# A change to a kernel

A Trainium2 kernel in raw Bass. Each change is traced through the code before it is run; then its result is given, and at the end why.

## The inputs

From the reference program:

~~~python
kernel_name = 'mk_seq_postln_d2_jaxref_r4_d88a14'
~~~

The reference program's inputs, by name, type and shape:

~~~text
L0_attn_x: float32 [4, 2048, 256]
L0_attn_Wq: float32 [256, 256]
L0_attn_bq: float32 [256]
L0_attn_Wk: float32 [256, 256]
L0_attn_bk: float32 [256]
L0_attn_Wv: float32 [256, 256]
L0_attn_bv: float32 [256]
L0_attn_Wo: float32 [256, 256]
L0_attn_bo: float32 [256]
L0_attn_orf: float32 [64, 16]
L0_ffn_w_gate: float32 [704, 256]
L0_ffn_w_up: float32 [704, 256]
L0_ffn_w_down: float32 [256, 704]
L1_attn_wq: float32 [256, 256]
L1_attn_wk_a: float32 [64, 256]
L1_attn_wk_b: float32 [256, 64]
L1_attn_wv_a: float32 [64, 256]
L1_attn_wv_b: float32 [256, 64]
L1_attn_wo: float32 [256, 256]
L1_ffn_w_router: float32 [256, 8]
L1_ffn_wi: float32 [8, 256, 1024]
L1_ffn_wo: float32 [8, 1024, 256]
~~~

## The kernel

This version passes the check below. Parts that the changes do not touch are left out, as marked.

~~~python
from collections import Counter
from contextlib import ExitStack
from itertools import chain
import numpy as np
import concourse.bass as bass
from concourse import mybir
F32 = mybir.dt.float32
BF16 = mybir.dt.bfloat16
I32 = mybir.dt.int32
U32 = mybir.dt.uint32
ALU = mybir.AluOpType
ACT = mybir.ActivationFunctionType
AX = mybir.AxisListType.X
P = 128
NT = 64
D = 256
# ... lines 17 to 29 left out
def keys_order(b):
# ... lines 31 to 33 left out
    for C in range(4 * b, 4 * b + 4):
        ahead = made(C + 1) if C % 4 < 3 else []
        for j in range(4):
            n = 4 * C + j
            yield [("phi", n)] + [("kv", n - 2)] * (n % 16 > 1)
# ... lines 39 to 42 left out
    yield [("kv", 16 * b + 14)]
    yield [("kv", 16 * b + 15), ("kvs", b)]
    yield [("kvt", b)]
def queries_order(b, chunks, way):
    stats = None
    for c in chunks:
# ... lines 49 to 59 stand in the diff
        stats = C
    yield []
    yield [("ap0", C)]
def beside_queries(plan, b, keys, weights):
    behind = {"q": (0, 2), "nq": (2,), "pq": (0, 1, 0, 1), "num": (0, 2), "o": (0, 1)}
    for units in queries_order(b, range(4), 0):
        plan += units + next(weights, [])
        for name, C in (u[:2] for u in units if u[0] in behind):
# ... lines 68 to 173 left out
def make_plan():
    plan, prepared, ready, rows, bg = [], set(), set(), set(), []
# ... lines 176 to 209 left out
        units = next(mx, None)
        if units:
            plan.extend(units)
            rows.update(u[1:] for u in units if u[0] == "R2")
# ... lines 214 to 219 stand in the diff
        beside_queries(plan, b, k, w)
        together(plan, k)
        if b == 1:
            together(plan, w)
            plan.extend(("rl", C) for C in range(8, CH))
    together(plan, queries_order(3, (0, 2), 0), queries_order(3, (1, 3), 1), chain(inputs_order(0), inputs_order(1)))
    plan.append(("phase1",))
# ... lines 227 to 234 left out
    for T in range(-1, NT + 7):
# ... lines 236 to 259 left out
        if T in (6, 8, 10, 12):
# ... lines 261 to 325 left out
        for stages in (("ob", "oc"), ("od",), ("oe",), ("og",)):
# ... lines 327 to 348 left out
        self.eng, self.seen = eng, {}
    def wait_ge(self, sem, value):
        if self.seen.get(sem.name, 0) < value:
            self.eng.wait_ge(sem, value)
            self.seen[sem.name] = value
A_STAGES = ("S", "R1", "pt", "pa", "px", "pp", "pv")
D_STAGES = ("M", "fo", "r6", "r8", "im")
def program(nc, t, ctx):
    plan = make_plan()
    at, a_no, d_no = {}, {}, {}
    before = {s: {} for s in ("num", "o", "wt")}
# ... lines 360 to 362 left out
        at[step] = times[step[0]]
# ... lines 364 to 369 left out
    def sem(name):
        return ctx.enter_context(nc.semaphore(name))
    def dram(name, shape, dt=F32):
        return nc.dram_tensor(name, shape, dt, kind="Internal").ap()
    ps = ctx.enter_context(nc.psum_tensor("ps", [P, 4096], F32))
    bank = lambda i, n=1: ps[:, 512 * i:512 * (i + n)]
# ... lines 376 to 407 left out
    WT = {n: take(f"W{n}T", [P, 2, 256]) for n in "qkvo"}
    bqk = {n: take(f"b{n}", [P, 2]) for n in "qk"}
    bvo = {n: take(f"b{n}", [P, 256]) for n in "vo"}
    Wblk = take("Wblk", [P, 512])
    n8 = take("n8", [P, 8])
    nq = take("nq", [P, 2, 96])
# ... lines 414 to 421 left out
    va = [take(f"va{i}", [P, 4, 16, 32]) for i in range(2)]
    ns = [take(f"ns{i}", [P, 4, 16]) for i in range(2)]
    phi = [take(f"phi{i}", [P, 1024]) for i in range(3)]
    phq = [take(f"phq{i}", [P, 4, 512]) for i in range(2)]
    rB = take("rB", [P, 512])
# ... lines 427 to 429 left out
    aT = [take(f"aT{i}", [P, 2, 512]) for i in range(2)]
# ... lines 431 to 554 left out
    for e, o in enumerate((0, 8192, 24576, stack_at, 4096, 12288, 16384, 28672)):
        top[0] = o
        wi.append(take(f"wi_e{e}", [P, 2, 1024]))
        wo.append(take(f"wo_e{e}", [P, 8, 256]))
    eo = [dram(f"eo{g}", (SLOTS + 1, D)) for g in range(2)]
    x1d = dram("x1d", (8192, D))
    x2d = dram("x2d", (8192, D))
    qd = dram("qd", (4, 6, 256, 2048), BF16)
    kd = dram("kd", (4, 6, 256, 2048), BF16)
    vdr = dram("vdr", (4, 16, 4, P, P))
    rd = dram("rd", (4, 512))
    (pe_k, pe_v, pe_kn, pe_phi, pe_kv, pe_kvt, pe_q, pe_nq, pe_pq, pe_den, pe_num, pe_o, pe_wt, pe_tt, pe_up,
     pe_dn, pe_fold, pe_A, pe_D, pe_V, pe_xt, pe_eu, pe_ed) = (sem(n) for n in (
# ... lines 568 to 580 stand in the diff
     pool_ps, pool_R2, pool_at) = (sem(n) for n in (
        "pool_setup", "pool_res", "pool_k2", "pool_phi", "pool_q", "pool_pq", "pool_eps",
        "pool_eps1", "pool_rstd", "pool_shift", "dve_wr", "pool_qx", "pool_ps", "pool_R2", "pool_at"))
    (ld_ident, ld_k, ld_v, ld_n, ld_orf, ld_q, ld_o, ld_selq, ld_w, ld_l1, ld_l2, ld_xc, ld_eb, ld_route, ld_rows, ld_at, ld_pk, ld_den) = (
        sem(n) for n in ("ld_ident", "ld_k", "ld_v", "ld_n", "ld_orf", "ld_q", "ld_o", "ld_selq", "ld_w", "ld_l1",
                         "ld_l2", "ld_xc", "ld_eb", "ld_route", "ld_rows", "ld_at", "ld_pk", "ld_den"))
    st_clear, st_x1, st_x2, st_parts, st_rd = (sem(n) for n in ("st_clear", "st_x1", "st_x2", "st_parts", "st_rd"))
    ld_x = [sem(f"ld_x{i}") for i in range(8)]
    ld_xk, ld_xq, ld_qk, ld_gp = (
        [sem(f"{n}{i}") for i in range(2)]
        for n in ("ld_xk", "ld_xq", "ld_qk", "ld_gp"))
    st_vst = [sem(f"st_vst{i}") for i in range(3)]
    ld_qm = [sem(f"ld_qm{i}") for i in range(4)]
    ld_we = [sem(f"ld_we{i}") for i in range(8)]
    ld_gx, st_of, st_fin, pool_of, dve_iv, pe_yt, act_yt = (
        sem(n) for n in ("ld_gx", "st_of", "st_fin", "pool_of", "dve_iv", "pe_yt", "act_yt"))
    st_er = [sem(f"st_er{i}") for i in range(6)]
# ... lines 598 to 617 left out
    v_bank = lambda C, g: bank(5 + g if C < 4 else 0)
    def tensor_program(eng):
        w = Once(eng)
        def mm(out, a, b, start=True, stop=True, skip=False):
            return eng.matmul(out, a, b, start=start, stop=stop, skip_group_check=skip)
        def tr(out, a, n=P):
            return eng.transpose(out, a, ident[0:n, 0:n])
        def k(C, ht):
# ... lines 626 to 628 left out
            if C < 4:
                if ht and C:
                    w.wait_ge(act_kn, at["kn", C - 1])
# ... lines 632 to 635 left out
            elif C % 4:
                w.wait_ge(act_kn, at["kn", C - 1])
            else:
                w.wait_ge(dve_kvt, C // 4)
            mm(o, WT["k"][:, 0, ht * P:(ht + 1) * P], xk[i][:, 0, :], True, False)
# ... lines 641 to 652 stand in the diff
                for k in range(2):
                    d = mm(v_bank(C, g)[:, 256 * j:256 * j + 256], xk[i][:, k, (2 * g + j) * P:(2 * g + j + 1) * P], WT["v"][:, k, :], k == 0, k == 1)
            d.then_inc(pe_v, 1)
        def kn(C):
# ... lines 657 to 663 stand in the diff
            d.then_inc(pe_kn, 1)
        def phi_(n):
            C, j = divmod(n, 4)
            w.wait_ge(act_k, at["k", C, 1])
            w.wait_ge(dve_setup, 4)
            if n:
                w.wait_ge(dve_phi, n)
            for ht in range(2):
                d = mm(bank(1 + ht), kT[C % 2][:, ht, j * P:(j + 1) * P], Wblk)
            d.then_inc(pe_phi, 1)
# ... lines 674 to 680 stand in the diff
            for G in range(4):
                for k in range(4):
                    h = 8 * (G // 2) + 2 * k + G % 2
# ... lines 684 to 689 stand in the diff
            w.wait_ge(act_kn, at["kn", 4 * b + 3])
            tr(bank(0)[:, 0:P], kvS[:, 0:P])
            tr(bank(0)[:, P:2 * P], kvS[:, P:2 * P]).then_inc(pe_kvt, 1)
        def wt(m, a):
# ... lines 694 to 700 stand in the diff
                if m == 2:
                    d = tr(bank(7)[0:n, kt * P:(kt + 1) * P], wxn[:, kt * 704 + a * P:kt * 704 + a * P + n])
                else:
                    d = tr(bank(7)[:, kt * P:kt * P + n], wxn[0:n, a * 256 + kt * P:a * 256 + (kt + 1) * P], n)
            d.then_inc(pe_wt, 1)
        def q(C, ht):
            i, b4 = C % 2, way_of(C)["banks"][0]
# ... lines 708 to 711 left out
            elif former(C) is not None:
                w.wait_ge(dve_o, at["o", former(C), 1])
            elif C:
                w.wait_ge(dve_kvt, 4)
# ... lines 716 to 718 left out
            mm(bank(b4), WT["q"][:, 1, ht * P:(ht + 1) * P], xq_[i][:, 1, :], False, True).then_inc(pe_q, 1)
        def nq_(C):
            b4 = way_of(C)["banks"][0]
# ... lines 722 to 724 left out
            mm(bank(b4)[0:96, :], nq[:, 0, :], way_of(C)["q2"][:, 0, :], True, False)
            mm(bank(b4)[0:96, :], nq[:, 1, :], way_of(C)["q2"][:, 1, :], False, True).then_inc(pe_nq, 1)
        def pq(C, ht, g):
            i, (b4, b5, b7) = C % 2, way_of(C)["banks"]
# ... lines 729 to 735 stand in the diff
                w.wait_ge(act_pq, at["pq", former(C), 1, 1])
            else:
                w.wait_ge(dve_phi, 64 if C else 0)
            for k in range(2):
                p = 2 * g + k
                mm(bank(b5 + k), Wblk[:, P * p:P * p + P], qT[i][:, ht, :], True, False)
            w.wait_ge(dve_nq, 3 * at["nq", C])
            w.wait_ge(pool_setup, 6)
            for k in range(2):
                d = mm(bank(b5 + k), selq[0:96, 4 * ht + 2 * g + k, :], way_of(C)["stk"][0:96, :], False, True)
            d.then_inc(pe_pq, 1)
        def num(C, ht):
            b4, b5, b7 = way_of(C)["banks"]
            phq = way_of(C)["phq"]
            V, Dn = kvV[C // 4 % 2], kvD[C // 4 % 2]
# ... lines 751 to 768 stand in the diff
                d = mm(bank(b4)[32 * k:32 * k + 32, :], V[:, 4 * ht + k, :], phq[ht][:, k, :])
            d.then_inc(pe_num, 1)
# ... lines 771 to 778 stand in the diff
                for k in range(2):
                    T = 2 * g + j
                    d = mm(bank(bb)[:, 256 * j:256 * j + 256], aT[C % 2][:, k, T * P:(T + 1) * P], WT["o"][:, k, :], k == 0, k == 1)
            d.then_inc(pe_o, 1)
        def phase1():
            w.wait_ge(dve_o, 32)
            w.wait_ge(act_wt, 18)
        def fold(i):
# ... lines 787 to 791 left out
            elif i == 1:
                w.wait_ge(act_fold, 1)
                for o in range(2):
                    d = mm(bank(6)[0:64, P * o:P * o + P], wkb[:, o, :], rot[:, o, :])
            elif i == 2:
                w.wait_ge(ld_l2, 64)
                w.wait_ge(dve_vst, 4)
                w.wait_ge(act_fold, 2)
# ... lines 800 to 854 left out
        def for_act(*step):
            w.wait_ge(act_A, max(0, a_no[step] - (1 if beside_ffn(step) else 3)))
# ... lines 857 to 860 left out
        def pt(b, c, k):
# ... lines 862 to 864 left out
            else:
                w.wait_ge(act_norm, c + 1)
                w.wait_ge(act_fold, 3)
# ... lines 868 to 872 left out
        def pa(b, c):
            w.wait_ge(act_A, a_of("pt", b, c, 1))
# ... lines 875 to 877 left out
            mm(o, wkaT[:, 1, :], x2T[:, 1, :], False, True).then_inc(pe_A, 1)
        def px(b, c):
            w.wait_ge(act_A, a_of("pt", b, c, 1))
# ... lines 881 to 886 left out
        def pp(b, c, qk, ht):
            w.wait_ge(act_fold, 2)
# ... lines 889 to 892 left out
            else:
                w.wait_ge(act_A, a_of("pa", b, c))
                d = mm(o, wkR[0:64, ht * P:(ht + 1) * P], lat[0:64, :])
            d.then_inc(pe_A, 1)
        def pv(b, c, j):
            w.wait_ge(act_A, a_of("pa", b, c))
            o = for_act("pv", b, c, j)
            mm(o[:, 0:256], lat[64:128, j * P:(j + 1) * P], wvb[64:128, :]).then_inc(pe_A, 1)
# ... lines 901 to 912 left out
        def S(n, st, i):
# ... lines 914 to 918 left out
            mm(o, KS[0:98, s, kt * P:(kt + 1) * P], QS[0:98, s, qc * 512:(qc + 1) * 512]).then_inc(pe_A, 1)
        def V(n, st):
            x = at["V", n, st]
            qc, kt = divmod(st, 16)
            w.wait_ge(act_A, a_of("S", n, st, 3))
            if kt == 0 and at["c1", n, qc] > 1:
                w.wait_ge(act_Ob, at["c1", n, qc] - 1)
# ... lines 926 to 928 left out
        def fo(T):
            b, q4 = T // 16, T // 4 % 4
            w.wait_ge(ld_at, 64 * at["og", 4 * b + 3, q4])
            w.wait_ge(act_fold, 3)
# ... lines 933 to 936 left out
        def r6(g):
# ... lines 938 to 940 left out
            mm(o, trib[:, P:2 * P], M.rearrange("p a b c -> p (a b c)")).then_inc(pe_D, 1)
        def r8(g):
            o = for_dve("r8", g)
            mm(o, trib[:, 0:P], M.rearrange("p a b c -> p (a b c)")).then_inc(pe_D, 1)
        def phase3():
            w.wait_ge(act_Ob, 64)
            w.wait_ge(act_A, a_no["phase3",])
# ... lines 948 to 954 left out
        def xt(g, b):
            w.wait_ge(ld_gx, 160 * (g + 1))
            if at["xt", g, b] > 1:
                w.wait_ge(act_xt, at["xt", g, b] - 1)
# ... lines 959 to 961 left out
        def eu(g, e, n):
            i, fs, x = e % 2, ((0, 1, 2), (3, 4, 5), (6, 7))[n], at["eu", g, e, n]
            w.wait_ge(act_xt, at["xt", g, (160 * e + 159) // P])
            w.wait_ge(ld_we[e], 32)
            if x > 3:
                w.wait_ge(act_eu, x - 3)
# ... lines 968 to 973 left out
        def ed(g, e):
            w.wait_ge(act_eu, at["eu", g, e, 2])
            if at["ed", g, e] > 1:
                w.wait_ge(act_ed, at["ed", g, e] - 1)
            for k in range(2):
                for f in range(8):
                    d = mm(bank(4)[:, 160 * k:160 * k + 160], wo[e][:, f, k * P:(k + 1) * P], h3[e % 2][:, f, :], f == 0, f == 7)
            d.then_inc(pe_ed, 1)
        def yt(g, b):
            x = 10 * g + b
            w.wait_ge(act_ed, 8 * g + (P * b + P - 1) // 160 + 1)
            w.wait_ge(act_yt, x)
            c = P * (b % 5)
# ... lines 987 to 993 stand in the diff
        for step in plan:
            if step[0] in stages:
                stages[step[0]](*step[1:])
    def scalar_program(eng):
        w = Once(eng)
        def copy(out, a):
            return eng.activation(out, a, ACT.Copy, bias=0.0, scale=1.0)
        def k(C, ht):
            w.wait_ge(pe_k, at["k", C, ht])
            w.wait_ge(ld_k, 32)
# ... lines 1004 to 1009 stand in the diff
                w.wait_ge(dve_phi, 4 * (C - 1))
            copy(flat(ns[C % 2]), k_bank(C, 1)[:, 0:64]).then_inc(act_kn, 1)
        def phi_(n):
            w.wait_ge(dve_phi, n + 1)
            eng.activation(phi[n % 3], phi[n % 3], ACT.Exp, bias=0.0, scale=1.0).then_inc(act_phi, 1)
        def kvs(b):
            w.wait_ge(pe_kv, 16 * (b + 1))
            w.wait_ge(pe_kvt, b)
            copy(kvS, bank(3)[:, 0:256]).then_inc(act_kvs, 1)
        def magnitude(c, xn):
            return eng.activation(c, xn, ACT.Abs, bias=0.0, scale=RAISE)
        def wa(m):
# ... lines 1022 to 1024 left out
        def xa(G):
# ... lines 1026 to 1028 left out
        def ha(p):
            w.wait_ge(dve_qh, QH * p + 5)
            magnitude(hc, hn[p % 2]).then_inc(act_ha, 1)
        def wt(m, a):
            w.wait_ge(pe_wt, at["wt", m, a])
# ... lines 1034 to 1039 left out
        def q(C, ht):
            b4 = way_of(C)["banks"][0]
            w.wait_ge(pe_q, at["q", C, ht])
            w.wait_ge(ld_q, 32)
            if C > 1:
                w.wait_ge(pe_num, at["num", C - 2, 1])
            eng.activation(qT[C % 2][:, ht, :], bank(b4), ACT.Identity, bias=bqk["q"][:, ht:ht + 1], scale=1.0).then_inc(act_q, 1)
        def nq_(C):
            b4 = way_of(C)["banks"][0]
            w.wait_ge(pe_nq, at["nq", C])
            if former(C) is not None:
                w.wait_ge(pe_num, at["num", former(C), 1])
            else:
                w.wait_ge(pe_kv, 64 if C else 0)
            copy(way_of(C)["stk"][0:96, :], bank(b4)[0:96, :]).then_inc(act_nq, 1)
        def pq(C, ht, g):
            b5 = way_of(C)["banks"][1]
            w.wait_ge(pe_pq, at["pq", C, ht, g])
            if former(C) is not None:
                w.wait_ge(pe_num, at["num", former(C), ht])
            elif C:
                w.wait_ge(pe_kv, 64)
# ... lines 1062 to 1064 left out
        def fold(i):
            w.wait_ge(pe_fold, i + 1)
            if i == 0:
                copy(flat(wqR), bank(6)).then_inc(act_fold, 1)
            elif i == 1:
                copy(wkR[0:64, :], bank(6)[0:64, 0:256]).then_inc(act_fold, 1)
            elif i == 3:
                copy(wo1[:, :, 256:264], bank(6)[:, 0:16].rearrange("p (a b) -> p a b", a=2)).then_inc(act_fold, 1)
# ... lines 1073 to 1109 left out
        def pt(b, c, k):
# ... lines 1111 to 1113 left out
            copy(x2T[:, k, :], o).then_inc(act_A, 1)
        def pa(b, c):
# ... lines 1116 to 1118 left out
            copy(lat, o).then_inc(act_A, 1)
        def px(b, c):
            o = from_pe("px", b, c)
            T0 = 16 * b + 4 * c
            copy(L[:, T0:T0 + 4, :].rearrange("p a b -> p (a b)"), o[:, 0:32]).then_inc(act_A, 1)
        def pp(b, c, qk, ht):
            w.wait_ge(pool_ps, 4 * (at["ps", b, c, qk] - 1))
            o = from_pe("pp", b, c, qk, ht)
            copy(pres[:, ht, :], o).then_inc(act_A, 1)
        def pv(b, c, j):
# ... lines 1129 to 1132 left out
            copy(vst[i][:, :, 0:16], o[:, 0:256].rearrange("p (a b) -> p a b", a=16)).then_inc(act_A, 1)
        def R1(n, qc):
            w.wait_ge(ld_rows, 128 * (at["R1", n, qc] - 1))
            o = from_pe("R1", n, qc)
            copy(mres[0:16, :], o[0:16, 0:P]).then_inc(act_A, 1)
        def S(n, st, i):
# ... lines 1139 to 1142 left out
            eng.activation(Pb[(u - 1) % 9], o, ACT.Exp, bias=0.0, scale=0.25).then_inc(act_A, 1)
        def c1(n, qc):
# ... lines 1145 to 1147 left out
            copy(Ob, bank(3)).then_inc(act_Ob, 1)
        def r2(g):
            w.wait_ge(dve_r1, g + 1)
            eng.activation(pr, tmp, ACT.Exp, bias=0.0, scale=1.0).then_inc(act_r2, 1)
        def xt(g, b):
# ... lines 1153 to 1160 left out
            copy(xT[:, :, c:c + P], bank(0)[:, 0:256].rearrange("p (k t) -> p k t", k=2)).then_inc(act_xt, 1)
        def eu(g, e, n):
# ... lines 1163 to 1166 left out
            eng.activation(flat(h3[i][:, fs[0]:fs[1], :]), bank(1 + (x - 1) % 3)[:, 0:160 * (fs[1] - fs[0])], ACT.Relu,
                           bias=0.0, scale=1.0).then_inc(act_eu, 1)
        def ed(g, e):
# ... lines 1170 to 1174 left out
            copy(yT[:, :, c:c + 160], bank(4)[:, 0:320].rearrange("p (k t) -> p k t", k=2)).then_inc(act_ed, 1)
        def yt(g, b):
            x = 10 * g + b
            w.wait_ge(pe_yt, x + 1)
            if x > 5:
# ... lines 1180 to 1186 stand in the diff
        for step in plan:
            if step[0] in stages:
                stages[step[0]](*step[1:])
    def vector_program(eng):
# ... lines 1191 to 1193 left out
        def quant(x, n, sc, rs, xn, own, made):
            eng.tensor_reduce(rs, blk(x), AX, ALU.max, apply_absolute_value=True).then_inc(own, 1)
            w.wait_ge(own, made + 1)
            eng.tensor_scalar(sc, rs, 1.0 / 6.0, 1e-12, ALU.mult, ALU.max).then_inc(own, 1)
            w.wait_ge(own, made + 2)
            eng.reciprocal(rs, sc).then_inc(own, 1)
            w.wait_ge(own, made + 3)
            eng.tensor_scalar(rs, rs, -(1.0 - 2.0 ** -24), None, ALU.mult).then_inc(own, 1)
            w.wait_ge(own, made + 4)
            eng.tensor_tensor(blk(xn), blk(x), wide(rs, n // 16, 16), ALU.mult).then_inc(own, 1)
        def norm_stats(x, step, tiles=4):
# ... lines 1205 to 1208 left out
            d.then_inc(dve_bn, 1)
            w.wait_ge(dve_bn, n)
            for j in range(tiles):
                d = eng.bn_aggr(mv[:, i, j, :], stat[:, i % 4, j, :])
            d.then_inc(dve_ag, 1)
        def norm_apply(x, of, tiles=4):
# ... lines 1215 to 1218 left out
            d.then_inc(dve_norm, 1)
        def setup():
            eng.memset(Wblk, 0.0).then_inc(dve_setup, 1)
            for v in va:
                eng.memset(v, 1.0).then_inc(dve_setup, 1)
            w.wait_ge(ld_orf, 128)
            eng.tensor_scalar(Wblk, Wblk, 0.5, None, ALU.mult).then_inc(dve_setup, 1)
            eng.memset(W[:, 1280:1536], 0.0).then_inc(dve_setup, 1)
        def wq(m):
# ... lines 1228 to 1230 left out
        def wb(m, i):
            w.wait_ge(act_wq, m + 1)
            w.wait_ge(dve_wr, 3 * m + i)
            if i == 0:
                d = eng.scalar_tensor_tensor(out=wxn, in0=wc, scalar=LEAST, in1=wxn, op0=ALU.max, op1=ALU.add)
            elif i == 1:
                d = eng.scalar_tensor_tensor(out=wxn, in0=wc, scalar=LEAST, in1=wxn, op0=ALU.max, op1=ALU.subtract)
# ... lines 1238 to 1253 stand in the diff
            w.wait_ge(act_kn, C + 1)
            if n > 2:
                w.wait_ge(pe_kv, n - 2)
            eng.tensor_tensor(phi[n % 3].rearrange("p (a b) -> p a b", a=16), bank(1, 2).rearrange("p (a b) -> p a b", a=16),
                              wide(ns[C % 2][:, j, :], 16, 64), ALU.add).then_inc(dve_phi, 1)
        def kvt(b):
            w.wait_ge(pe_kvt, b + 1)
            w.wait_ge(pool_setup, 5)
            if b > 1:
                w.wait_ge(pe_num, at["num", 4 * b - 5, 1])
            V, Dn = kvV[b % 2], kvD[b % 2]
            kv = bank(0)[:, 0:256].rearrange("p (a b) -> p a b", a=8)
# ... lines 1266 to 1268 left out
            eng.tensor_copy(Dn[64:128, :, 16:32], kv[64:128, :, 16:32]).then_inc(dve_kvt, 1)
        def nq_(C):
            f, b4, x = way_of(C), way_of(C)["banks"][0], 3 * at["nq", C]
            stk, m2, sr = f["stk"], f["m2"], f["sr"]
            w.wait_ge(act_nq, at["nq", C])
            if C == 13:
                w.wait_ge(pe_kv, 64)
            eng.tensor_tensor(sr[0:96, :], bank(b4)[0:96, :], stk[0:96, :], ALU.subtract).then_inc(dve_nq, 1)
            w.wait_ge(dve_nq, x - 2)
            eng.tensor_copy(stk[32:64, :], sr[32:64, :])
            eng.tensor_copy(m2[64:96, :], sr[64:96, :]).then_inc(dve_nq, 1)
            w.wait_ge(dve_nq, x - 1)
            eng.tensor_tensor(stk[64:96, :], sr[64:96, :], m2[64:96, :], ALU.subtract).then_inc(dve_nq, 1)
        def num(C, ht):
# ... lines 1283 to 1295 stand in the diff
            w.wait_ge(pool_res, C + 1)
            x = X[:, 4 * C + 2 * g:4 * C + 2 * g + 2, :]
            eng.tensor_tensor(x, bank(bb).rearrange("p (a b) -> p a b", a=2), x, ALU.add).then_inc(dve_o, 1)
        def st0(C):
            w.wait_ge(dve_o, at["o", C, 1])
            norm_stats(X[:, 4 * C:4 * C + 4, :], ("st0", C))
        def ap0(C):
            norm_apply(X[:, 4 * C:4 * C + 4, :], ("st0", C))
        def fold(i):
            if i == 0:
                w.wait_ge(pe_o, 32)
                for v in vst:
                    eng.memset(v, 1.0).then_inc(dve_vst, 1)
                eng.memset(lat[:, 0:P], 1.0 / D).then_inc(dve_vst, 1)
# ... lines 1310 to 1313 left out
        def qx(G):
            i = G % 2
            w.wait_ge(dve_norm, norm_at["ap0", G])
            if G < 2:
                w.wait_ge(pe_v, 32)
# ... lines 1319 to 1325 left out
        def up(T):
# ... lines 1327 to 1331 left out
            eng.tensor_tensor(hh[p % 2][:, 704 * b:704 * b + 704].rearrange("p (a b) -> p a b", a=2),
                              bank(2, 2).rearrange("p (a b) -> p a b", a=2)[:, :, 0:352],
                              sg[b].rearrange("p (a b) -> p a b", a=2), ALU.mult).then_inc(dve_up, 1)
# ... lines 1335 to 1341 left out
        def qb(p):
# ... lines 1343 to 1345 left out
            eng.scalar_tensor_tensor(out=hn[i], in0=hc, scalar=LEAST, in1=hn[i], op0=ALU.max, op1=ALU.add).then_inc(dve_qh, 1)
        def qc(p):
# ... lines 1348 to 1351 left out
            eng.tensor_tensor(blk(hn[i]), blk(hn[i]), wide(hs[i][0], 88, 16), ALU.mult).then_inc(dve_rh, 1)
        def da(T):
            w.wait_ge(pe_dn, T + 1)
            eng.tensor_tensor(X[:, T, :], bank(7)[:, 0:256], X[:, T, :], ALU.add).then_inc(dve_da, 1)
# ... lines 1356 to 1375 left out
        def ob(n, qc):
            x = at["ob", n, qc]
            w.wait_ge(ld_pk, 16 * x)
            eng.reciprocal(pk, pk).then_inc(dve_den, 1)
        def fo(T):
            w.wait_ge(ld_eb, 16 * (T // 4 + 1))
            o = from_pe("fo", T)
            w.wait_ge(act_A, a_of("px", T // 16, T // 4 % 4))
            eng.tensor_tensor(eb[:, T % 4, :], o[:, 0:256], eb[:, T % 4, :], ALU.add)
            eng.tensor_tensor(L[:, T, :], o[:, 256:264], L[:, T, :], ALU.add).then_inc(dve_D, 1)
# ... lines 1386 to 1411 left out
        def r3(g):
            w.wait_ge(act_r2, g + 1)
# ... lines 1414 to 1443 left out
        def r8(g):
            o = from_pe("r8", g)
            w.wait_ge(dve_route, made[0])
            eng.tensor_tensor(pos, o, inc, ALU.add).then_inc(dve_D, 1)
# ... lines 1448 to 1477 left out
        def iv(g, j):
# ... lines 1479 to 1483 left out
            eng.tensor_tensor(mvt[j % 2], Bk[:, ks, :].unsqueeze(2).to_broadcast([P, 8, 5, 10]),
                              K5.rearrange("p k t c -> p (k t) c")[:, ks, :].unsqueeze(3).to_broadcast([P, 8, 5, 10]), ALU.mult).then_inc(dve_iv, 1)
        def im(g, j):
            o = from_pe("im", g, j)[:, 0:50].rearrange("p (a b) -> p a b", a=5)
            if j:
                w.wait_ge(dve_D, d_of("im", g, j - 1))
                eng.tensor_tensor(acc, o, acc, ALU.add).then_inc(dve_D, 1)
# ... lines 1491 to 1503 left out
        def yw(g, b):
# ... lines 1505 to 1508 left out
            eng.scalar_tensor_tensor(out=z, in0=er[:, (10 * g + b) % 6, :], scalar=gt[g][:, 0, b:b + 1], in1=z,
                                     op0=ALU.mult, op1=ALU.add).then_inc(dve_mix, 1)
        def yp(g, f):
# ... lines 1512 to 1514 left out
            for j in range(5):
                d = eng.scalar_tensor_tensor(out=z[:, j, :], in0=y[:, j, :], scalar=gt[g][:, 1, 5 * f + j:5 * f + j + 1], in1=z[:, j, :],
                                             op0=ALU.mult, op1=ALU.add)
            d.then_inc(dve_mix, 1)
            w.wait_ge(dve_mix, mix_at["yp", g, f])
# ... lines 1520 to 1526 stand in the diff
                  "yn": yn}
        for step in plan:
            if step[0] in stages:
                stages[step[0]](*step[1:])
    def pool_program(eng):
        w = Once(eng)
        def setup():
            eng.memset(nhalf, -0.5).then_inc(pool_setup, 1)
            for v in kvV + kvD:
                eng.memset(v, 0.0).then_inc(pool_setup, 1)
            w.wait_ge(ld_selq, 16)
            eng.tensor_copy(flat(selq[0:96]), flat(phq[0][0:96, 0:2, :])).then_inc(pool_setup, 1)
# ... lines 1539 to 1545 stand in the diff
            w.wait_ge(pe_kn, C - 1 if C > 1 else 0)
            x = kT[C % 2][:, ht, :]
            eng.tensor_tensor(k2[C % 2][:, ht, :], x, x, ALU.mult).then_inc(pool_k2, 1)
        def phi_(n):
            w.wait_ge(act_phi, n + 1)
            eng.tensor_scalar(phi[n % 3], phi[n % 3], 1e-6, 0.125, ALU.add, ALU.mult).then_inc(pool_phi, 1)
        def q(C, ht):
            w.wait_ge(act_q, at["q", C, ht])
            if former(C) is not None:
                w.wait_ge(pe_nq, at["nq", former(C)])
# ... lines 1556 to 1558 left out
            eng.tensor_tensor(way_of(C)["q2"][:, ht, :], x, x, ALU.mult).then_inc(pool_q, 1)
        def pq(C, ht, g):
            x = way_of(C)["phq"][ht][:, 2 * g:2 * g + 2, :]
            w.wait_ge(act_pq, at["pq", C, ht, g])
            eng.tensor_scalar(x, x, 1e-6, 0.125, ALU.add, ALU.mult).then_inc(pool_pq, 1)
        def stats(*step):
            n = stats_at[step]
            i = (n - 1) % 8
            w.wait_ge(dve_ag, n)
            w.wait_ge(pool_setup, 1)
            k = 5 if step[0] == "yp" else 4
            eng.tensor_scalar(vpe[:, i, 0:k], mv[:, i, 0:k, 1], EPS_LN, None, ALU.add).then_inc(pool_eps, 1)
            w.wait_ge(pool_eps, n)
            eng.tensor_tensor(rstd[:, i, 0:k], vpe[:, i, 0:k], nhalf[:, 0:k], ALU.pow).then_inc(pool_rstd, 1)
        def oe(n, qc):
            w.wait_ge(act_Ob, at["c1", n, qc])
            w.wait_ge(ld_den, 16 * at["oe", n, qc])
            eng.tensor_tensor(den, Ob, den, ALU.mult).then_inc(pool_at, 1)
        def st0(C):
            stats("st0", C)
        def st1(T0):
            i = (stats_at["st1", T0] - 1) % 8
            stats("st1", T0)
            eng.tensor_scalar(shift[:, i, :], mv[:, i, 0:4, 0], -1.0, None, ALU.mult).then_inc(pool_eps1, 1)
            w.wait_ge(pool_eps1, T0 // 4 + 1)
            w.wait_ge(pool_rstd, stats_at["st1", T0])
            eng.tensor_tensor(shift[:, i, :], shift[:, i, :], rstd[:, i, 0:4], ALU.mult).then_inc(pool_shift, 1)
# ... lines 1586 to 1589 left out
        def of(T0):
# ... lines 1591 to 1593 left out
            eng.tensor_tensor(c, mv[:, i, 0:4, 1], rstd[:, i, 0:4], ALU.mult).then_inc(pool_of, 1)
            w.wait_ge(pool_of, x + 1)
            eng.tensor_tensor(c, c, rstd[:, i, 0:4], ALU.mult).then_inc(pool_of, 1)
            w.wait_ge(pool_of, x + 2)
            eng.tensor_scalar(c, c, EPS_LN, None, ALU.add).then_inc(pool_of, 1)
# ... lines 1599 to 1624 left out
        def ps(b, c, qk):
            x = at["ps", b, c, qk]
            w.wait_ge(st_parts, 96 * (x - 1))
            w.wait_ge(act_A, a_of("pp", b, c, qk, 1))
# ... lines 1629 to 1635 left out
        def R2(n, qc):
            x = 3 * at["R2", n, qc]
            w.wait_ge(act_A, a_of("R1", n, qc))
# ... lines 1639 to 1671 left out
        def ys(g, f):
            w.wait_ge(dve_norm, norm_at["yn", g, f])
# ... lines 1674 to 1678 left out
        stages = {"setup": setup, "res": res, "k": k, "phi": phi_, "q": q, "pq": pq, "st0": st0, "st1": st1, "st2": st2,
                  "yp": yp, "of": of, "xb": xb, "phase2": phase2, "ps": ps, "oe": oe, "R2": R2, "gx": gx,
                  "gp": gp, "ys": ys}
        for step in plan:
            if step[0] in stages:
                stages[step[0]](*step[1:])
    def sync_program(eng):
        w = Once(eng)
        load = eng.dma_start
        rows = lambda d, T0: d[P * T0:P * T0 + 512, :].rearrange("(a p) d -> p a d", p=P)
        def fetch(C, buf, s):
            load(flat(buf), t["xT"][C, :, :]).then_inc(s, 16)
        def setup():
            load(bqk["k"], t["bk"]).then_inc(ld_k, 16)
# ... lines 1693 to 1699 stand in the diff
            load(n8, t["n8"]).then_inc(ld_n, 16)
            load(flat(nq), t["nq"]).then_inc(ld_n, 16)
            fetch(1, xk[1], ld_xk[1])
            load(ident, t["ident"]).then_inc(ld_ident, 16)
            load(flat(WT["q"]), t["WqT"]).then_inc(ld_q, 16)
# ... lines 1705 to 1710 stand in the diff
        def rl(C):
            if C == 8:
                w.wait_ge(pe_wt, 18)
            load(X[:, 4 * C:4 * C + 4, :], rows(t["x"], 4 * C)).then_inc(ld_x[C % 8], 16)
        def w0():
            w.wait_ge(dve_setup, 5)
# ... lines 1717 to 1728 left out
        def v(C, g):
            if g and C + 2 < CH:
                w.wait_ge(pe_v, at["v", C, 1])
                fetch(C + 2, xk[C % 2], ld_xk[C % 2])
        def fq(C):
# ... lines 1734 to 1736 left out
        def phase1():
            w.wait_ge(pe_o, 32)
# ... lines 1739 to 1762 left out
        def pv(b, c, j):
            i = (at["pv", b, c, j] - 1) % 3
            w.wait_ge(act_A, a_of("pv", b, c, j))
# ... lines 1766 to 1793 left out
        def oa(n, qc):
            x = at["oa", n, qc]
            w.wait_ge(act_Ob, x)
# ... lines 1797 to 1822 left out
        def ap2(T0):
            w.wait_ge(dve_norm, norm_at["ap2", T0])
# ... lines 1825 to 1855 left out
        stages = {"setup": setup, "rl": rl, "w0": w0, "wl": wl, "v": v, "fq": fq, "phase1": phase1, "ap1": ap1, "phase2": phase2,
# ... lines 1857 to 1872 left out
def layout(inputs):
    f = lambda a: np.ascontiguousarray(np.asarray(a))
    x = np.asarray(inputs["L0_attn_x"]).reshape(8192, D)
    a = {"x": f(x), "xT": f(x.reshape(CH, 512, 2, P).transpose(0, 3, 2, 1).reshape(CH, P, 1024))}
    kt = lambda w, n: f(np.asarray(w).T.reshape(-1, P, n).transpose(1, 0, 2).reshape(P, -1))
    for n in "qkvo":
# ... lines 1879 to 1886 stand in the diff
    a["wd"] = f(inputs["L0_ffn_w_down"])
    a["wq1"] = f(np.asarray(inputs["L1_attn_wq"]).reshape(2, P, D).transpose(1, 0, 2).reshape(P, -1))
    a["wkvaT"] = kt(np.concatenate([np.asarray(inputs["L1_attn_wk_a"]), np.asarray(inputs["L1_attn_wv_a"])], 0), P)
    a["wkb"] = f(np.asarray(inputs["L1_attn_wk_b"]).reshape(2, P, 64).transpose(1, 0, 2).reshape(P, -1))
    a["wvbT"] = f(np.asarray(inputs["L1_attn_wv_b"]).T)
    a["wo1T"] = kt(inputs["L1_attn_wo"], D)
    a["wo1"] = f(np.asarray(inputs["L1_attn_wo"]).reshape(2, P, D).transpose(1, 0, 2).reshape(P, -1))
    a["wr"] = f(np.asarray(inputs["L1_ffn_w_router"]).reshape(2, P, 8).transpose(1, 0, 2).reshape(P, 16))
    a["wi"] = f(np.asarray(inputs["L1_ffn_wi"]).reshape(8, 2, P, 1024).transpose(0, 2, 1, 3).reshape(8, P, 2048))
    a["wo2"] = f(np.asarray(inputs["L1_ffn_wo"]).reshape(8, 8, P, D).transpose(0, 2, 1, 3).reshape(8, P, 2048))
    n8, nq, sq = np.zeros((P, 8), np.float32), np.zeros((P, 2, 96), np.float32), np.zeros((96, 8, 2, 64), np.float32)
# ... lines 1898 to 1944 left out
~~~

## The check

Each version is built for the chip and then run in the instruction-level simulator with its race detector on. The run must end, and the outputs must be finite and agree with the reference within bounds. A version can fail by a data race, a semaphore race, a deadlock, NaN or inf, wrong values, a read of memory that it has not written, or a refusal by the build. The simulator fills memory that was never written with NaN and refuses most reads of bytes that still belong to an earlier tile. The race detector takes semaphore waits and drains, with what follows from them, as order. Queue order serves between TensorE's matmuls and transposes, except in the row-tile case below; on another engine it does not order a compute instruction's write after an earlier compute instruction's read, whatever the distance. It also counts as data races, when nothing orders them, two engines on one PSUM bank and 32-partition quadrant, reads included; two matmuls from different row tiles of one tiling mode into one bank and quadrant; and two Pool instructions in which different Q7 cores both read or both write the same 16 partitions, the cores being counted from each operand's start partition. A wait on an engine's compute instruction covers its earlier compute instructions. Most reads of SBUF or PSUM bytes last written under another tensor's name are refused, padding included.

## Change 1, to the kernel above

~~~diff
--- before.py
+++ after.py
@@ -49,11 +49,11 @@
         C = 4 * b + c
         for ht in range(2):
             yield [("q", C, ht)]
-        yield [("fq", C), ("nq", C), ("res", C)]
+        yield [("fq", C), ("nq", C)]
         for ht in range(2):
             for g in range(2):
                 yield [("pq", C, ht, g)]
-            yield [("num", C, ht)] + ([("ap0", stats)] if stats is not None and ht == 0 else [])
+            yield [("num", C, ht)] + ([("res", C)] if ht else [("ap0", stats)] if stats is not None else [])
         yield []
         for g in range(2):
             yield [("o", C, g)] + ([("st0", C)] if g else [])
@@ -214,6 +214,7 @@
     plan.append(("setup",))
     w = weights_order()
     together(plan, keys_order(0))
+    plan.append(("bo",))
     plan.append(("w0",))
     for b in range(3):
         k = keys_order(b + 1)
@@ -568,13 +569,13 @@
         "pe_k", "pe_v", "pe_kn", "pe_phi", "pe_kv", "pe_kvt", "pe_q", "pe_nq", "pe_pq", "pe_den", "pe_num", "pe_o",
         "pe_wt", "pe_tt", "pe_up", "pe_dn", "pe_fold", "pe_A", "pe_D", "pe_V", "pe_xt", "pe_eu", "pe_ed"))
     (act_k, act_kn, act_phi, act_kvs, act_q, act_nq, act_pq, act_wq, act_wt, act_xa, act_ha, act_tt, act_up, act_norm, act_fold, act_A,
-     act_Ob, act_r2, act_xt, act_eu, act_ed) = (sem(n) for n in (
+     act_Ob, act_r2, act_xt, act_eu, act_ed, act_v, pe_bo) = (sem(n) for n in (
         "act_k", "act_kn", "act_phi", "act_kvs", "act_q", "act_nq", "act_pq", "act_wq", "act_wt", "act_xa", "act_ha", "act_tt", "act_up", "act_norm",
-        "act_fold", "act_A", "act_Ob", "act_r2", "act_xt", "act_eu", "act_ed"))
-    (dve_setup, dve_v, dve_phi, dve_kvt, dve_nq, dve_rec, dve_at, dve_o, dve_bn, dve_ag, dve_norm,
+        "act_fold", "act_A", "act_Ob", "act_r2", "act_xt", "act_eu", "act_ed", "act_v", "pe_bo"))
+    (dve_setup, dve_phi, dve_kvt, dve_nq, dve_rec, dve_at, dve_o, dve_bn, dve_ag, dve_norm,
      dve_wq, dve_qx, dve_qh, dve_rh, dve_up, dve_da, dve_D, dve_mx, dve_den, dve_vst, pool_ones, dve_tri,
      dve_route, dve_r1, dve_rM, dve_slots, dve_mix) = (sem(n) for n in (
-        "dve_setup", "dve_v", "dve_phi", "dve_kvt", "dve_nq", "dve_rec", "dve_at", "dve_o",
+        "dve_setup", "dve_phi", "dve_kvt", "dve_nq", "dve_rec", "dve_at", "dve_o",
         "dve_bn", "dve_ag", "dve_norm", "dve_wq", "dve_qx", "dve_qh", "dve_rh", "dve_up", "dve_da", "dve_D", "dve_mx",
         "dve_den", "dve_vst", "pool_ones", "dve_tri", "dve_route", "dve_r1", "dve_rM", "dve_slots", "dve_mix"))
     (pool_setup, pool_res, pool_k2, pool_phi, pool_q, pool_pq, pool_eps, pool_eps1, pool_rstd, pool_shift, dve_wr, pool_qx,
@@ -641,12 +642,12 @@
             mm(o, WT["k"][:, 1, ht * P:(ht + 1) * P], xk[i][:, 1, :], False, True).then_inc(pe_k, 1)
         def v(C, g):
             i = C % 2
-            w.wait_ge(ld_v, 32)
+            w.wait_ge(ld_v, 16)
             if C < 4:
                 if C:
-                    w.wait_ge(dve_v, at["v", C - 1, g])
+                    w.wait_ge(act_v, at["v", C - 1, g])
             elif g:
-                w.wait_ge(dve_v, at["v", C, 0])
+                w.wait_ge(act_v, at["v", C, 0])
             else:
                 w.wait_ge(act_k, at["k", C, 1])
             for j in (0, 1):
@@ -657,7 +658,7 @@
             w.wait_ge(pool_k2, at["k", C, 1])
             w.wait_ge(ld_n, 32)
             if C >= 4:
-                w.wait_ge(dve_v, at["v", C, 1])
+                w.wait_ge(act_v, at["v", C, 1])
             for j in range(4):
                 for ht in range(2):
                     d = mm(k_bank(C, 1)[:, 16 * j + 8 * ht:16 * j + 8 * ht + 8], k2[C % 2][:, ht, j * P:(j + 1) * P], n8)
@@ -674,7 +675,7 @@
         def kv(n):
             C, j = divmod(n, 4)
             w.wait_ge(pool_phi, n + 1)
-            w.wait_ge(dve_v, at["v", C, 1])
+            w.wait_ge(act_v, at["v", C, 1])
             first = n % 16 == 0
             if first and n:
                 w.wait_ge(act_kvs, n // 16)
@@ -684,6 +685,11 @@
                     d = mm(bank(3)[32 * k:32 * k + 32, 64 * G:64 * G + 64], va[C % 2][:, j, h, :], phi[n % 3][:, 64 * h:64 * h + 64],
                            first and G == 0, False, True)
             d.then_inc(pe_kv, 1)
+        def bo():
+            w.wait_ge(ld_o, 48)
+            for k in range(2):
+                d = mm(bank(7)[:, 0:256], bvo["v"][:, k * P:(k + 1) * P], WT["o"][:, k, :], k == 0, k == 1)
+            d.then_inc(pe_bo, 1)
         def kvt(b):
             w.wait_ge(act_kvs, b + 1)
             w.wait_ge(ld_ident, 16)
@@ -694,7 +700,8 @@
             w.wait_ge(dve_wr, 3 * (m + 1))
             w.wait_ge(ld_ident, 16)
             w.wait_ge(act_wt, at["wt", m, a] - 1)
-            w.wait_ge(dve_rec, before["num"]["wt", m, a])
+            w.wait_ge(dve_rec, 2 * before["num"]["wt", m, a])
+            w.wait_ge(dve_setup, 6)
             w.wait_ge(dve_o, before["o"]["wt", m, a])
             n = 64 if a == 5 else P
             for kt in range(2):
@@ -729,7 +736,7 @@
             w.wait_ge(act_q, at["q", C, 1])
             w.wait_ge(dve_setup, 4)
             if C == 0:
-                w.wait_ge(dve_v, at["v", 3, 1])
+                w.wait_ge(act_v, at["v", 3, 1])
             if ht or g:
                 w.wait_ge(act_pq, at["pq", C, (2 * ht + g - 1) // 2, (g + 1) % 2])
             elif former(C) is not None:
@@ -751,18 +758,19 @@
             w.wait_ge(pool_pq, at["pq", C, ht, 1])
             w.wait_ge(dve_kvt, C // 4 + 1)
             if ht:
-                w.wait_ge(dve_rec, at["num", C, 0])
+                w.wait_ge(dve_rec, 2 * at["num", C, 0])
             elif former(C) is not None:
                 w.wait_ge(dve_o, at["o", former(C), 0])
             else:
                 w.wait_ge(act_kvs, 4 if C else 0)
             if b7 == 7:
                 w.wait_ge(act_wt, before["wt"]["num", C, ht])
+                w.wait_ge(dve_setup, 6)
             for k in range(4):
                 d = mm(bank(b7)[32 * k:32 * k + 32, :], Dn[:, 4 * ht + k, :], phq[ht][:, k, :])
             d.then_inc(pe_den, 1)
             if ht:
-                w.wait_ge(dve_at, at["num", C, 0])
+                w.wait_ge(dve_at, 2 * at["num", C, 0])
             else:
                 w.wait_ge(dve_nq, 3 * at["nq", C])
             for k in range(4):
@@ -771,8 +779,8 @@
         def o(C, g):
             b4, b5, b7 = way_of(C)["banks"]
             bb = (b7, b4)[g]
-            w.wait_ge(dve_at, at["num", C, 1])
-            w.wait_ge(ld_o, 32)
+            w.wait_ge(dve_at, 2 * at["num", C, 1] - 1 + g)
+            w.wait_ge(ld_o, 48)
             if bb == 7:
                 w.wait_ge(act_wt, before["wt"]["o", C, g])
             for j in range(2):
@@ -987,7 +995,7 @@
             for k in range(2):
                 d = tr(bank(5)[:, P * k:P * k + P], yT[:, k, c:c + P])
             d.then_inc(pe_yt, 1)
-        stages = {"k": k, "v": v, "kn": kn, "phi": phi_, "kv": kv, "kvt": kvt, "wt": wt, "q": q, "nq": nq_, "pq": pq, "num": num,
+        stages = {"k": k, "v": v, "kn": kn, "phi": phi_, "kv": kv, "bo": bo, "kvt": kvt, "wt": wt, "q": q, "nq": nq_, "pq": pq, "num": num,
                   "o": o, "phase1": phase1, "fold": fold, "tt": tt, "up": up, "dn": dn, "phase2": phase2, "pt": pt, "pa": pa, "px": px,
                   "pp": pp, "pv": pv, "M": M_, "R1": R1, "S": S, "V": V, "fo": fo,
                   "r6": r6, "r8": r8, "im": im, "phase3": phase3, "xt": xt, "eu": eu, "ed": ed, "yt": yt}
@@ -1004,6 +1012,13 @@
             if C > 1:
                 w.wait_ge(pe_phi, 4 * (C - 1))
             eng.activation(kT[C % 2][:, ht, :], k_bank(C, ht), ACT.Identity, bias=bqk["k"][:, ht:ht + 1], scale=1.0).then_inc(act_k, 1)
+        def v(C, g):
+            w.wait_ge(pe_v, at["v", C, g])
+            w.wait_ge(dve_setup, 3)
+            if C > 1:
+                w.wait_ge(pe_kv, 4 * (C - 1))
+            copy(va[C % 2][:, 2 * g:2 * g + 2, :, 0:16].rearrange("p j h d -> p (j h) d"),
+                 v_bank(C, g).rearrange("p (a b) -> p a b", b=16)).then_inc(act_v, 1)
         def kn(C):
             w.wait_ge(pe_kn, C + 1)
             if C > 1:
@@ -1180,7 +1195,7 @@
                 w.wait_ge(st_er[x % 6], 16 * (x // 6))
                 w.wait_ge(dve_mix, mix_at["yw", *divmod(x - 6, 10)])
             copy(er[:, x % 6, :], bank(5)[:, 0:256]).then_inc(act_yt, 1)
-        stages = {"k": k, "kn": kn, "phi": phi_, "kvs": kvs, "wa": wa, "xa": xa, "ha": ha, "wt": wt, "q": q, "nq": nq_, "pq": pq,
+        stages = {"k": k, "v": v, "kn": kn, "phi": phi_, "kvs": kvs, "wa": wa, "xa": xa, "ha": ha, "wt": wt, "q": q, "nq": nq_, "pq": pq,
                   "fold": fold, "tt": tt,
                   "up": up, "ap1": ap1, "phase2b": phase2b, "pt": pt, "pa": pa, "px": px, "pp": pp, "pv": pv, "R1": R1, "S": S,
                   "c1": c1, "r2": r2, "xt": xt, "eu": eu, "ed": ed, "yt": yt}
@@ -1238,16 +1253,9 @@
             else:
                 d = eng.tensor_tensor(blk(wxn), blk(wxn), wide(wsc, 96, 16), ALU.mult)
             d.then_inc(dve_wr, 1)
-        def v(C, g):
-            w.wait_ge(pe_v, at["v", C, g])
-            w.wait_ge(ld_v, 32)
-            w.wait_ge(dve_setup, 3)
-            if C > 1:
-                w.wait_ge(pe_kv, 4 * (C - 1))
-            for j in (0, 1):
-                d = eng.tensor_tensor(va[C % 2][:, 2 * g + j, :, 0:16], v_bank(C, g)[:, 256 * j:256 * j + 256].rearrange("p (a b) -> p a b", a=16),
-                                      bvo["v"].rearrange("p (a b) -> p a b", a=16), ALU.add)
-            d.then_inc(dve_v, 1)
+        def bo():
+            w.wait_ge(pe_bo, 1)
+            eng.tensor_tensor(bvo["o"], bank(7)[:, 0:256], bvo["o"], ALU.add).then_inc(dve_setup, 1)
         def phi_(n):
             C, j = divmod(n, 4)
             w.wait_ge(pe_phi, n + 1)
@@ -1283,13 +1291,15 @@
             f, (b4, b5, b7) = way_of(C), way_of(C)["banks"]
             x = at["num", C, ht]
             w.wait_ge(pe_den, x)
-            w.wait_ge(dve_at, x - 1)
-            eng.reciprocal(f["rB"], bank(b7)).then_inc(dve_rec, 1)
-            w.wait_ge(dve_rec, x)
-            w.wait_ge(pe_num, x)
+            w.wait_ge(dve_at, 2 * (x - 1))
             if C > 1:
                 w.wait_ge(pe_o, at["o", C - 2, 1])
-            eng.tensor_tensor(aT[C % 2][:, ht, :], bank(b4), f["rB"], ALU.mult).then_inc(dve_at, 1)
+            for i in range(2):
+                c = slice(256 * i, 256 * i + 256)
+                eng.reciprocal(f["rB"][:, c], bank(b7)[:, c]).then_inc(dve_rec, 1)
+                w.wait_ge(dve_rec, 2 * x - 1 + i)
+                w.wait_ge(pe_num, x)
+                eng.tensor_tensor(aT[C % 2][:, ht, c], bank(b4)[:, c], f["rB"][:, c], ALU.mult).then_inc(dve_at, 1)
         def o(C, g):
             bb = (way_of(C)["banks"][2], way_of(C)["banks"][0])[g]
             w.wait_ge(pe_o, at["o", C, g])
@@ -1520,7 +1530,7 @@
             norm_stats(z, ("yp", g, f), 5)
         def yn(g, f):
             norm_apply(xr[g][:, 5 * f:5 * f + 5, :], ("yp", g, f), 5)
-        stages = {"setup": setup, "wq": wq, "wb": wb, "v": v, "phi": phi_, "kvt": kvt, "nq": nq_, "num": num, "o": o, "st0": st0,
+        stages = {"setup": setup, "wq": wq, "wb": wb, "bo": bo, "phi": phi_, "kvt": kvt, "nq": nq_, "num": num, "o": o, "st0": st0,
                   "ap0": ap0, "fold": fold, "qx": qx, "up": up, "qa": qa, "qb": qb, "qc": qc, "da": da, "st1": st1,
                   "phase2b": phase2b, "MR": MR, "mx": mx, "ob": ob, "fo": fo, "st2": st2, "ap2": ap2, "r0": r0, "r1": r1,
                   "r3": r3, "r4": r4, "r5": r5, "r6": r6, "r7": r7, "r8": r8, "r9": r9, "r10": r10, "iv": iv, "im": im, "it": it, "yw": yw, "yp": yp,
@@ -1539,7 +1549,7 @@
         def res(C):
             x = X[:, 4 * C:4 * C + 4, :]
             w.wait_ge(ld_x[C % 8], 16 * (C // 8 + 1))
-            w.wait_ge(ld_o, 32)
+            w.wait_ge(dve_setup, 6)
             eng.tensor_tensor(x, x, bvo["o"].unsqueeze(1).to_broadcast([P, 4, D]), ALU.add).then_inc(pool_res, 1)
         def k(C, ht):
             w.wait_ge(act_k, at["k", C, ht])
@@ -1693,7 +1703,6 @@
             load(flat(WT["k"]), t["WkT"]).then_inc(ld_k, 16)
             fetch(0, xk[0], ld_xk[0])
             load(flat(WT["v"]), t["WvT"]).then_inc(ld_v, 16)
-            load(bvo["v"], t["bv"]).then_inc(ld_v, 16)
             w.wait_ge(dve_setup, 1)
             for h in range(8):
                 load(Wblk[16 * h:16 * h + 16, 64 * h:64 * h + 64], t["orfT"]).then_inc(ld_orf, 16)
@@ -1705,6 +1714,7 @@
             load(flat(WT["o"]), t["WoT"]).then_inc(ld_o, 16)
             load(bqk["q"], t["bq"]).then_inc(ld_q, 16)
             load(bvo["o"], t["bo"]).then_inc(ld_o, 16)
+            load(bvo["v"], t["bv"]).then_inc(ld_o, 16)
             load(flat(phq[0][0:96, 0:2, :]), t["selq"]).then_inc(ld_selq, 16)
             fetch(0, xq_[0], ld_xq[0])
             fetch(1, xq_[1], ld_xq[1])
@@ -1879,8 +1889,8 @@
         a[f"W{n}T"] = kt(inputs[f"L0_attn_W{n}"], D)
     for n in "qk":
         a[f"b{n}"] = f(np.asarray(inputs[f"L0_attn_b{n}"]).reshape(2, P).T)
-    for n in "vo":
-        a[f"b{n}"] = f(np.broadcast_to(np.asarray(inputs[f"L0_attn_b{n}"]).reshape(1, D), (P, D)))
+    a["bo"] = f(np.broadcast_to(np.asarray(inputs["L0_attn_bo"]).reshape(1, D), (P, D)))
+    a["bv"] = f(np.repeat(np.asarray(inputs["L0_attn_bv"]).reshape(2, P).T, P, axis=1))
     a["orfT"] = f(np.asarray(inputs["L0_attn_orf"]).T)
     a["wg"] = f(inputs["L0_ffn_w_gate"])
     a["wu"] = f(inputs["L0_ffn_w_up"])
~~~

### Trace

1. The hunks, in order.
- queries_order: ("res", C) moves from beside ("nq", C) to after ("num", C, 1); ap0 stays with ht 0.
- make_plan: ("bo",) is added after keys_order(0).
- Semaphores: act_v and pe_bo are added, dve_v is removed.
- PE v, kn, kv, pq: dve_v becomes act_v; ld_v goes from 32 to 16.
- PE bo: new matmuls into bank 7 from bvo["v"] and WT["o"].
- PE wt, num, o: dve_rec and dve_at counts are doubled, dve_setup 6 is added for bank 7, o waits `2 * at["num", C, 1] - 1 + g`, and ld_o becomes 48.
- ACT v: new copy into va. DVE v is removed; DVE bo is added.
- DVE num: two halves of 256 columns, two increments each of dve_rec and dve_at.
- Pool res waits dve_setup 6. Sync loads bv under ld_o. layout repeats bv along columns.

2. Is the folded bias the same arithmetic? The "ones" columns of va produce the denominator with the same phi weights, so adding bv to every v adds bv to num/den. It then passes through Wo. `np.repeat(bv.reshape(2, P).T, P, axis=1)` gives columns 0-127 = bv[p] and 128-255 = bv[128+p]. Each bo matmul takes a 128x128 block as lhsT against WT["o"][:, k, :], so every output row is the sum of bv times WoT. Values agree.

3. Who writes bvo["v"] and bvo["o"] before their reads? Three loads raise ld_o: 16 + 16 + 16 = 48. PE bo waits 48, the full total, so no partial count is mistaken. DVE bo waits pe_bo 1, which follows from it, and adds bank 7 (one PSUM input) into bvo["o"]. Pool res waits dve_setup 6. Setup gives 1 (Wblk), 2 and 3 (va), 4 (scale), 5 (W), and bo gives 6. The count fits.

4. Is bank 7 free at bo? Which bank k uses for C < 4 is among the omitted lines. Whichever it is, PE kvt(0), directly ahead of bo, waits `act_kn, at["kn", 3]`, and ACT's earlier k copies are covered by that wait. Afterwards the next users of bank 7 on PE are wt and num, both waiting dve_setup 6, and o comes after num. This closes.

5. ACT v: the output is `va[...][:, 2g:2g+2, :, 0:16]`, with j stride 512 = 16 × 32, so (j h) merges to a single step of 32; shapes are [P, 32, 16] on both sides. ScalarE may read PSUM. It waits dve_setup 3 for the ones memset and pe_kv 4(C-1) for va reuse. PE waits act_v before rewriting v_bank, before kn at C >= 4 and in kv. Could the move to ACT deadlock? For C = 2, ACT v needs kv(3), whose phi steps come earlier on ACT. The order inside the left-out keys_order lines is not visible, so that point stays open but shows no cycle in print.

6. res moved: DVE o(C, g) waits pool_res C+1, and res(C) stands before o(C, 0) in the plan. In the final block the two generators have matching step lists, so 12 precedes 13 if together takes them in turn; its body is omitted. Pool needs only dve_setup and ld_x, which come early. No cycle appears.

7. DVE num, by hand. Take x = at["num", C, 1]. Order on the engine: reciprocal of bank(b7)[:, 0:256], dve_rec = 2x-1; multiply into aT columns 0:256, dve_at = 2x-1; reciprocal of bank(b7)[:, 256:512], dve_rec = 2x; multiply columns 256:512, dve_at = 2x. The first-half multiply waits dve_rec 2x-1 and pe_num x. The waits of num itself on PE, `dve_rec, 2 * at["num", C, 0]` before den is rewritten and `dve_at, 2 * at["num", C, 0]` before bank b4 is rewritten, cover both halves. wt's doubled count also covers both.

8. PE o, by hand. g = 0: bb = b7 and the wait is dve_at >= 2x-1. aT columns: T = 2g+j = 0, 1, so columns 0:256, exactly what the first multiply wrote. Is the destination free, though? `bank(bb)[:, 256 * j:256 * j + 256]` for j = 0, 1 is the whole of bank b7. At dve_at = 2x-1 the second reciprocal, `bank(b7)[:, 256:512]`, comes later in DVE order and may not have started. So j = 1 overwrites denominators still to be read. The j = 0 write also puts PE on the same bank and quadrants as the DVE read, which the Trainium skill's PSUM page treats as a collision whatever the columns. Before the change the single multiply followed the only reciprocal, so the wait covered it.

9. Does another wait order the second reciprocal ahead of o(C, 0)? ld_o 48 no; act_wt concerns ACT reads only. A wt between num(C, 1) and o(C, 0) on PE would wait dve_rec 2x, and a later phi could wait on a DVE step after num. Neither is certain in each chunk. In the last block, `together(plan, queries_order(3, (0, 2), 0), queries_order(3, (1, 3), 1), ...)`, the keys are finished and the weights were drained at b == 1. For C = 12 the PE work in between can be num(13, 1), which waits on dve_rec and dve_at of num(13, 0), ahead of num(12, 1)'s second half on DVE under alternating order. For the last chunk, num(15, 1) is followed by o(15, 0) with only its dve_at wait of 2x-1. Nothing printed orders it.

10. For g = 1: bb = b4 and the wait is dve_at 2x, after both multiplies have read b4. That half is clean. aT reuse in DVE num waits pe_o of C-2, both groups, which is clean.

11. Weighing. The bias fold, the ACT move and the counts hold as printed. The fault is that o(C, 0) is released by the first half's multiply while the second half's reciprocal of the same bank b7 is still due. The missing order exists on any schedule that the race detector examines, and possible wrong values would only follow from it. The forecast is a data race on PSUM bank b7 between TensorE's o write and VectorE's second reciprocal read.

Verdict before the run: it fails with a data race (chance of passing: 4 in 100).

### Result

The version failed with a data race.

~~~text
PsumBankConflict: PSUM bank conflict (core 0): PE WRITE(ps) and the earlier DVE READ(ps) both use PSUM bank 7, partitions 0-31, and nothing orders them: the earlier instruction is DVE instruction #43 and engine PE is only synchronized with DVE instructions through #42.
Prior Instruction I-37080 : DVE Reciprocal out=[dt.float32@rB_set+256:[[512, 128], [1, 256]]] in=[dt.float32@ps_set+3840:[[4096, 128], [1, 256]]]  update:S[dve_rec]++1
Current Instruction I-573 :  PE Matmult wait:S[dve_at]>=3 out=[dt.float32@ps_set+3584:[[4096, 128], [1, 256]]] in=[dt.float32@WoT_set:[[512, 128], [1, 256]], dt.float32@aT0_set:[[1024, 128], [1, 128]]] start_tensor_calc=True stop_tensor_calc=False tile_size=(128, 128) tile_position=(0, 0) 
~~~

## Trying a fix

Step 8 found this. The wait `dve_at` >= 3 belongs to `o(0, 0)` with x = 2. DVE #42 is the first half's multiply, #43 the reciprocal reading ps from 3840, bank 7's second half. PE writes from 3584. A wait for `dve_rec` 2x must be added; the early `dve_at` count can stay.

~~~diff
--- before.py
+++ after.py
@@ -780,4 +780,5 @@
             b4, b5, b7 = way_of(C)["banks"]
             bb = (b7, b4)[g]
+            w.wait_ge(dve_rec, 2 * at["num", C, 1])
             w.wait_ge(dve_at, 2 * at["num", C, 1] - 1 + g)
             w.wait_ge(ld_o, 48)
~~~

The second reciprocal raises `dve_rec` to 2x, so PE writes bank b7 only after its last denominator read. The second multiply reads bank b4 and writes other columns of aT, so it may still run. It does not wait for `o` of the same chunk, so no cycle arises. The remaining risk is a fault hidden behind this one, such as the later `res` against the second loads on `ld_x`, whose order rests partly on left-out lines. Chance of passing: 86 in 100.

The patched version passed the check.

The run confirms that waiting for `dve_rec` 2x orders bank b7's last reciprocal before `o(C, 0)`; the patched version was not run on a chip. The patch cures the fault. It gives up only the overlap of `o(C, 0)` with the second reciprocal; the second multiply may still run beside it. For `o(C, 1)` the new wait adds nothing, as `dve_at` 2x implies it. The pass showed no race on `ld_x`, the risk that the forecast left to unseen lines.

## Why change 1 failed

The deciding rule is the Trainium skill's PSUM page: a TensorE write and a VectorE read on one bank and quadrant at once raise `PSUM_COLLISION`, whatever the columns. Before the change, `o` waited for a multiply that followed `num`'s only, full-width reciprocal, so the same wait covered VectorE's reads of b7. Results on a chip could be wrong whenever the two overlap (not run).

The trace in hindsight. Step 8 decided it, with both the overwrite of `256:512` and the bank conflict.

Step 4 holds: whichever bank `k_bank` picks, the wait for `kn(3)` covers ACT's earlier copies. For C < 4, `v_bank` is printed as `bank(5 + g if C < 4 else 0)`, bank 6 at most; only `k_bank` is unseen. Step 5 left the keys order open, and steps 6 and 9 guessed how `together` interleaves. The repair touches none of these, and the patched version's pass settles them for the simulator only. Step 9's choice of the last block was needless: the fault shows already at C = 0.

To carry over. When a consumer's wait is lowered to the first half of a split operation, check every later half's reads of the bank the consumer overwrites, not only the data it consumes; in PSUM, accesses by two engines to disjoint columns of one bank and quadrant still conflict if nothing orders them.
